# A change to a kernel

A Trainium2 kernel in raw Bass. Each change is traced through the code before it is run; then its result is given, and at the end why.

## The inputs

The reference program's inputs, by name, type and shape:

~~~text
x: float32 [8192, 64]
adj: float32 [8192, 8192]
L0_gnn_weight: float32 [64, 64]
L1_gnn_W1: float32 [64, 64]
L1_gnn_wih1: float32 [192, 64]
L1_gnn_whh1: float32 [192, 64]
L1_gnn_bih1: float32 [192]
L1_gnn_bhh1: float32 [192]
L1_gnn_W2: float32 [64, 64]
L1_gnn_wih2: float32 [192, 64]
L1_gnn_whh2: float32 [192, 64]
L1_gnn_bih2: float32 [192]
L1_gnn_bhh2: float32 [192]
~~~

## The kernel

This version passes the check below.

~~~python
from collections import Counter
from contextlib import ExitStack
import numpy as np
import concourse.bass as bass
from concourse import mybir
from concourse.alu_op_type import AluOpType as ALU
N, C = 8192, 64
P = 128
B = 512
NB = N // B
KT = B // P
EPS = 1e-5
G = 3 * C
SLOTS = 13
BANKS = 4
HOLDS = 5
SUMS = 3
SQUARE = 32
LAST = 2 * NB - 1
BACKS = 4
WEIGHTS_LOAD, WEIGHTS_ROW = 150, 8
FIRST = ((15, 16), (12, 15), (8, 12), (0, 8))
US = {"double": 3.46, "single": 1.74, "block": 2.49, "landing": 2.2, "project": 0.6, "turn": 0.6, "gates": 1.55,
      "back": 0.45, "flush": 0.75, "norm": 3.6, "root": 0.5, "h": 0.8, "turned": 2.6, "lay": 0.6, "laid": 3.8, "unturn": 0.6, "spread": 3.8, "rest": 30.0, "reset": 0.5, "argument": 0.95,
      "update": 0.95, "keep": 0.95, "tanh": 0.5, "state": 0.95, "y3": 0.5, "halves": 1.0, "hop": 0.2, "begin": 9.0, "inputs": 8.0}
NEVER = 1e9
PRODUCTS = {"A1": (1,), "D1": (1, 2), "B": (2,), "D3": (3, 2), "A3": (3,)}
class Plan:
    def __init__(self):
        self.order = {"pe": [], "dve": [], "act": []}
        self.uses, self.loads, self.groups, self.gates = [], [], [], []
        self.free = {"pe": US["begin"], "dve": 0.0, "act": 0.0}
        self.bank_free = [0.0] * BANKS
        self.slot_free = [0.0] * SLOTS
        self.slot_loads = [0] * SLOTS
        self.slot_last = [None] * SLOTS
        self.dma = US["inputs"]
        self.gates_free = 0.0
        self.issued = self.stated = 0
        self.known = {2: {}, 3: {}}
        self.held = {}
        self.joins = {}
        self.left = Counter({(p, r): NB for p in (1, 2, 3) for r in range(NB)})
        self.coming, self.steps, self.number = [], [], 0
        self.run()
    def later(self, at, engine, stage, arg, us, then=None):
        self.number += 1
        self.coming.append((at, self.number, engine, stage, arg, us, then))
        self.coming.sort(key=lambda x: x[:2])
    def advance(self, upto):
        while self.coming and self.coming[0][0] <= upto:
            at, _, engine, stage, arg, us, then = self.coming.pop(0)
            end = max(at, self.free[engine]) + us
            self.free[engine] = end
            self.order[engine].append((stage, arg))
            if then:
                then(end + US["hop"])
    def step(self, at, stage, arg):
        self.number += 1
        self.steps.append((at, self.number, stage, arg))
    def ended(self, product, row, at):
        if product == 1:
            self.step(at, "project", row)
        else:
            self.joined(self.gates.index((product, row)), at, 1 + (product == 2))
    def joined(self, e, at, parts):
        self.joins.setdefault(e, []).append(at)
        if len(self.joins[e]) == parts:
            self.step(max(self.joins[e]), "gates", e)
    def opened(self, e, at, free=True):
        self.known[3][self.gates[e][1]] = at
        if free:
            self.gates_free = at
    def do_step(self, at, stage, arg):
        self.order["pe"].append((stage, arg))
        self.free["pe"] = at + US[stage]
        after = self.free["pe"] + US["hop"]
        if stage == "project":
            def known(at):
                self.known[2][arg] = at
                self.later(at + US["rest"] * (arg == NB - 1), "dve", "lay", arg, US["lay"],
                           lambda at: self.later(at, "act", "laid", arg, US["laid"]))
            def h(at):
                self.later(at, "dve", "h", arg, US["h"], known)
            self.later(after, "dve", "norm", arg, US["norm"], lambda at: self.later(at, "act", "root", arg, US["root"], h))
        elif stage == "back":
            self.later(after, "act", "y3", arg, US["y3"], lambda at: self.opened(arg, at))
        else:
            self.issued += 1
            product, row = self.gates[arg]
            def state(at):
                self.stated += 1
                if product == 2:
                    self.later(at, "act", "halves", arg, US["halves"])
                    if sum(p == 2 for p, _ in self.gates[:arg]) < BACKS:
                        self.step(at, "back", arg)
                    else:
                        self.gates_free = at
                        self.later(at, "dve", "unturn", arg, US["unturn"], lambda at: self.later(
                            at, "act", "spread", arg, US["spread"], lambda at: self.opened(arg, at, free=False)))
            def update(at):
                done.append(at)
                self.gates_free = max(done) if product == 3 and len(done) == 2 else NEVER
                self.later(at, "dve", "keep", arg, US["keep"])
            def tanh(at):
                done.append(at)
                self.gates_free = max(done) if product == 3 and len(done) == 2 else NEVER
                self.later(at, "act", "tanh", arg, US["tanh"],
                           lambda at: arg != LAST - 1 and
                           self.later(at, "dve", "state", arg, US["state"] + 0.45 * (product == 3), state))
            done = []
            self.gates_free = NEVER
            self.later(after - 0.3, "act", "update", arg, US["update"], update)
            self.later(after - 0.5, "act", "reset", arg, US["reset"],
                       lambda at: self.later(at, "dve", "argument", arg, US["argument"], tanh))
    def close(self):
        if not self.groups or self.groups[-1]["closed"]:
            return
        g, group = len(self.groups) - 1, self.groups[-1]
        group["closed"] = True
        def flushed(at):
            self.bank_free[g % BANKS] = at
            for product, row in group["ends"]:
                self.ended(product, row, at)
        us = US["flush"] * (1 if group["kind"] == "D" and not group["ends"] else 2)
        self.later(self.free["pe"] + US["hop"], "dve", "flush", g, us, flushed)
    def ready(self, kind, row, k):
        second = self.known[2].get(k, NEVER) if kind in ("D1", "D3", "B") else 0.0
        third = self.known[3].get(k, NEVER) if kind in ("D3", "A3") else 0.0
        for p in PRODUCTS[kind]:
            if p > 1 and self.left[p, row] == 1 and (self.stated, self.issued)[p - 2] <= len(self.gates) - SUMS:
                return NEVER
        return max(second, third)
    def use(self, kind, row, k, hold):
        if not self.groups or self.groups[-1]["closed"] or (self.groups[-1]["kind"], self.groups[-1]["row"]) != (kind[0], row):
            self.close()
            self.advance(self.free["pe"])
            bank = len(self.groups) % BANKS
            while self.bank_free[bank] == NEVER:
                self.advance(self.coming[0][0])
            begin, self.bank_free[bank] = max(self.free["pe"], self.bank_free[bank]), NEVER
            self.groups.append({"kind": kind[0], "row": row, "products": PRODUCTS[kind], "closed": False, "ends": []})
        else:
            begin = self.free["pe"]
        group = self.groups[-1]
        if (row, k) in self.held:
            load = self.held.pop((row, k))
            first = False
            slot = self.loads[load]["slot"]
        else:
            slot = min(range(SLOTS), key=lambda s: (self.slot_free[s], s))
            self.dma = max(self.dma, self.slot_free[slot] + US["landing"]) + US["block"]
            begin = max(begin, self.dma + US["hop"])
            load = len(self.loads)
            first = True
            self.loads.append({"block": (row, k), "slot": slot, "turn": self.slot_loads[slot], "after": self.slot_last[slot]})
            self.slot_loads[slot] += 1
        for product in PRODUCTS[kind]:
            self.left[product, row] -= 1
            if not self.left[product, row]:
                group["ends"].append((product, row))
                if product > 1:
                    self.gates.append((product, row))
                    if product == 2:
                        def turned(at, e=len(self.gates) - 1):
                            self.later(at, "act", "turned", e, US["turned"], lambda at: self.joined(e, at, 2))
                        self.later(max(self.free["pe"], begin - US["hop"]), "dve", "turn", len(self.gates) - 1, US["turn"], turned)
        self.order["pe"].append(("use", len(self.uses)))
        self.uses.append({"kind": kind, "row": row, "k": k, "load": load, "first": first,
                          "group": len(self.groups) - 1, "opens": "last" not in group})
        group["last"] = len(self.uses) - 1
        self.slot_last[slot] = len(self.uses)
        self.free["pe"] = max(begin, self.free["pe"]) + US["double" if kind[0] == "D" else "single"]
        self.slot_free[slot] = NEVER if hold else self.free["pe"]
        if hold:
            self.held[row, k] = load
        if group["ends"]:
            self.close()
    def run(self):
        todo = []
        for r in range(NB):
            column = [("D1", i, r - 1) for i in range(r + 1, NB) if r]
            todo += column * (r <= 2) + [("A1", r, k) for k in range(NB - 1, r - 1, -1)] + [("D1", r, r - 1)] * (r > 0)
            todo += [("B", r, r)] + column * (r > 2)
        for r in range(NB - 1, -1, -1):
            todo += [("D3", r, k) for k in range(NB - 1, r, -1)]
            todo += [("A3", i, r + 1 + (r < 2)) for i in range(r + 1 + (r < 2), NB) if r != 1]
        todo += [("A3", i, k) for i in range(NB) for k in (1, 0) if k <= i]
        def due():
            found = [x for x in self.steps if x[0] <= self.free["pe"] and (x[2:] == ("gates", LAST) or x[2] != "gates" or self.gates_free <= self.free["pe"])]
            return min(found) if found else None
        while todo or self.coming or self.steps:
            now = self.free["pe"]
            self.advance(now)
            if step := due():
                self.steps.remove(step)
                self.do_step(now, *step[2:])
                continue
            if use := next((x for x in todo if self.ready(*x) <= now), None):
                todo.remove(use)
                self.use(*use, hold=use[0] == "A1" and use[1] == use[2])
                continue
            early = next((x for x in todo if x[0] == "D3" and self.ready("B", *x[1:]) <= now), None)
            if early:
                _, row, k = early
                todo.remove(early)
                todo.insert(next(n for n, x in enumerate(todo) if x[0] == "A3" and x[2] == k), ("A3", row, k))
                self.use("B", row, k, hold=len(self.held) < HOLDS)
                continue
            self.close()
            waits = [x[0] for x in self.steps] + [at for of in self.known.values() for at in of.values()]
            waits += [self.gates_free] + [x[0] for x in self.coming[:1]]
            self.free["pe"] = min((x for x in waits if now < x < NEVER), default=now)
def build(nc, blocks, x, consts_in_, staged_in, out):
    f32 = mybir.dt.float32
    ACT = mybir.ActivationFunctionType
    AX = mybir.AxisListType
    plan = Plan()
    USES, LOADS, GROUPS, GATES = plan.uses, plan.loads, plan.groups, plan.gates
    FIRST_LAYER = {e: sum(p == 2 for p, _ in GATES[:e]) for e, (product, _) in enumerate(GATES) if product == 2}
    HALVES = {GATES[e][1]: i + 1 for i, e in enumerate(arg for stage, arg in plan.order["act"] if stage == "halves")}
    STEPS_TO, steps = {}, 0
    for stage, e in plan.order["dve"]:
        if stage in ("argument", "keep", "state"):
            steps += 1
            STEPS_TO[stage, e] = steps
            steps += stage == "state" and GATES[e][0] == 3
    ctx = ExitStack()
    with ctx:
        def sb(name, shape, dt=f32):
            return ctx.enter_context(nc.sbuf_tensor(name, shape, dt))
        def pb(name, shape):
            return ctx.enter_context(nc.psum_tensor(name, shape, f32))
        def sem(name):
            return ctx.enter_context(nc.semaphore(name))
        raw = sb("raw", [P, SLOTS, KT, B])
        part = sb("part", [P, NB, B])
        x1w = sb("x1w", [P, NB * KT * C + 2 * C])
        x1 = x1w[:, :NB * KT * C].rearrange("p (b k c) -> p b k c", b=NB, k=KT)
        y13 = sb("y13", [P, NB, KT, C])
        y2 = sb("y2", [P, NB, KT, C])
        consts = sb("consts", [P, P + 2 * G])
        w0 = x1w[:, NB * KT * C:]
        ident = consts[:, :P]
        wc = [consts[:, P + i * G:P + (i + 1) * G] for i in range(2)]
        bias = sb("bias", [P, 2, 5])
        agg = sb("agg", [P, B // 2])
        mt_all = sb("mt", [P, SUMS, B])
        mt = [mt_all[:, i, :] for i in range(SUMS)]
        dev = sb("dev", [P, KT, C])
        yt = [sb(f"yt{i}", [P, KT, C]) for i in range(2)]
        sq = sb("sq", [P, KT, C])
        st = sb("st", [P, 5, KT])
        r = sb("r", [P, B // 2])
        z = [sb(f"z{i}", [P, B // 2]) for i in range(2)]
        z_off = [sb(f"z_off{i}", [P, B // 2]) for i in range(2)]
        zh = [sb(f"zh{i}", [P, B // 2]) for i in range(2)]
        n = [sb(f"n{i}", [P, B // 2]) for i in range(2)]
        h_new = sb("h_new", [P, B // 2])
        acc = pb("acc", [P, BANKS, B])
        ps = pb("ps", [P, 4, B])
        ps_r, ps_z = ps[:, 0, :B // 2], ps[:, 0, B // 2:]
        ps_nh = ps[:, 1, :B // 2]
        ps_ni = ps[:, 2, :B // 2]
        ps_y3 = ps[:, 3, B // 2:]
        ps_x = ps[:, 3, :B // 2]
        ps_f = ps[:, 0, :]
        SIDES = (slice(0, C), slice(C, P))
        def gate_banks(e):
            if e < LAST:
                return ps_r, ps_z, ps_nh, ps_ni
            return acc[:, 0, :B // 2], acc[:, 0, B // 2:], acc[:, 1, :B // 2], acc[:, 2, :B // 2]
        def r_of(e):
            return r[:, :] if e < LAST else yt[0][:, :, :].rearrange("p k c -> p (k c)")
        SQUARES = [slice(i, i + SQUARE) for i in range(0, P, SQUARE)]
        def piece(ap, s):
            return ap.rearrange("p (c s n) -> p s c n", s=2, n=P)[:, s, :, :]
        def packed(ap):
            return ap.rearrange("p (c n) -> p c n", n=P)
        def rows_of(batch, first):
            lo, hi = FIRST[batch]
            return part[:, first:first + 4, :].rearrange("p a (k c) -> p (a k) c", c=C)[:, :(hi - lo) * KT, :]
        def x_rows(batch):
            lo, hi = FIRST[batch]
            return x1[:, lo:hi, :, :].rearrange("p a k c -> p (a k) c")
        def y1_rows(batch):
            lo, hi = FIRST[batch]
            return y13[:, lo:hi, :, :].rearrange("p a k c -> p (a k) c")
        def stat(batch, i):
            lo, hi = FIRST[batch]
            at = (batch * 5 + i) * 32
            return part[:, 8:10, :].rearrange("p a b -> p (a b)")[:, at:at + (hi - lo) * KT]
        def spread(batch, i):
            lo, hi = FIRST[batch]
            return stat(batch, i).unsqueeze(2).to_broadcast([P, (hi - lo) * KT, C])
        staged = mt_all[:, :, :].rearrange("p a b -> p (a b)")[:, :8 * C + 12]
        fold_l = staged[:C, :2 * C].rearrange("p (l c) -> p l c", l=2)
        fold_r = staged[:C, 2 * C:8 * C].rearrange("p (l c) -> p l c", l=2)
        bias_raw = staged[:, 8 * C:].rearrange("p (l c) -> p l c", l=2)
        loaded = [sem(f"loaded{s}") for s in range(SLOTS)]
        used = sem("used")
        flush_half = sem("flush_half")
        flushed = sem("flushed")
        x_in = [sem(f"x_in{b}") for b in range(len(FIRST))]
        consts_in = sem("consts_in")
        zeroed = sem("zeroed")
        table_in = sem("table_in")
        bias_step = sem("bias_step")
        folded = sem("folded")
        weights_ready = sem("weights_ready")
        y1_step = sem("y1_step")
        y1_dev = sem("y1_dev")
        y1_sq = sem("y1_sq")
        y1_var = sem("y1_var")
        y1_std = sem("y1_std")
        y1_inv = sem("y1_inv")
        y1_ready = sem("y1_ready")
        e1_agg = sem("e1_agg")
        e1_out = sem("e1_out")
        e1_step = sem("e1_step")
        e1_var = sem("e1_var")
        e1_std = sem("e1_std")
        e1_inv = sem("e1_inv")
        y2_ready = sem("y2_ready")
        x_lay = sem("x_lay")
        x_laid = sem("x_laid")
        g_turn = sem("g_turn")
        g_turned = sem("g_turned")
        g_sum = sem("g_sum")
        g_reset = sem("g_reset")
        g_new = sem("g_new")
        g_r = sem("g_r")
        g_z = sem("g_z")
        g_step = sem("g_step")
        g_arg = sem("g_arg")
        g_n = sem("g_n")
        g_state = sem("g_state")
        g_back = sem("g_back")
        g_halves = sem("g_halves")
        y3_ready = sem("y3_ready")
        g_pool = sem("g_pool")
        g_last = sem("g_last")
        stored = sem("stored")
        block = ctx.enter_context(nc.Block())
        CONSTS = 2
        @block.sync
        def _(sp):
            for b, (lo, hi) in enumerate(FIRST):
                end = hi * KT * C if b else NB * KT * C + 2 * C
                sp.dma_start(x1w[:, lo * KT * C:end], x[:, lo * KT * C:end]).then_inc(x_in[b], 16)
            for i, load in enumerate(LOADS):
                if i == WEIGHTS_LOAD:
                    sp.dma_start(staged, staged_in).then_inc(consts_in, 16)
                    sp.dma_start(consts[:, :], consts_in_).then_inc(consts_in, 16)
                row, k = load["block"]
                slot = load["slot"]
                if load["after"] is not None:
                    sp.wait_ge(used, load["after"])
                sp.dma_start(raw[:, slot, :, :].rearrange("p k b -> p (k b)"), blocks[row, k, :, :])\
                    .then_inc(loaded[slot], 16)
            for product, row in GATES:
                if product == 3:
                    e = GATES.index((product, row))
                    if e == LAST:
                        sp.wait_ge(g_last, 1)
                    else:
                        sp.wait_ge(g_state, e + 1)
                    sp.dma_start(out[row, :, :], x1[:, row, :, :]).then_inc(stored, 16)
            sp.wait_ge(stored, 16 * NB)
        @block.scalar
        def _(act):
            act.wait_ge(zeroed, 1)
            nc.scalar.activation(st[:, 1, :], st[:, 0, :], ACT.Sqrt).then_inc(table_in, 1)
            def y1_square(b):
                act.wait_ge(y1_dev, b + 1)
                nc.scalar.activation(rows_of(b, 4), rows_of(b, 0), ACT.Square).then_inc(y1_sq, 1)
            def y1_root(b):
                act.wait_ge(y1_var, b + 1)
                nc.scalar.activation(stat(b, 3), stat(b, 2), ACT.Sqrt).then_inc(y1_std, 1)
            for b in range(len(FIRST)):
                y1_square(b)
                y1_root(b)
            def root(row):
                act.wait_ge(e1_var, row + 1)
                nc.scalar.activation(st[:, 3, :], st[:, 2, :], ACT.Sqrt).then_inc(e1_std, 1)
            def turned(e):
                act.wait_ge(g_turn, FIRST_LAYER[e] + 1)
                if e >= SUMS:
                    act.wait_ge(g_state, e - SUMS + 1)
                of = yt[FIRST_LAYER[e] % 2][:, :, :].rearrange("p k (h f) -> p k h f", f=SQUARE)
                to = mt[e % SUMS][:C, :].rearrange("p (k n) -> p k n", k=KT)
                for h in range(C // SQUARE):
                    for at in SQUARES:
                        last = nc.scalar.copy(to[SQUARES[h], :, at], of[at, :, h, :])
                last.then_inc(g_turned, 1)
            def laid(row):
                act.wait_ge(x_lay, row + 1)
                of = sq[:, :, :].rearrange("p (c s) (h f) -> p s h c f", s=2, f=SQUARE)
                to = x1[:, row, :, :].rearrange("p k c -> p (k c)").rearrange("p (c n) -> p c n", n=P)
                for s in range(2):
                    for h in range(C // SQUARE):
                        for at in SQUARES:
                            last = nc.scalar.copy(to[SQUARES[2 * s + h], :, at], of[at, s, h, :, :])
                last.then_inc(x_laid, 1)
            def reset(e):
                act.wait_ge(g_reset, e + 1)
                if e and e < LAST:
                    act.wait_ge(g_arg, e)
                nc.scalar.activation(r_of(e), gate_banks(e)[0], ACT.Sigmoid, bias=bias[:, GATES[e][0] - 2, 0:1]).then_inc(g_r, 1)
            def update(e):
                layer = GATES[e][0] - 2
                act.wait_ge(g_reset, e + 1)
                if e >= 2:
                    act.wait_ge(g_state, e - 1)
                ps_z = gate_banks(e)[1]
                nc.scalar.activation(z[e % 2][:, :], ps_z, ACT.Sigmoid, bias=bias[:, layer, 1:2])
                nc.scalar.activation(z_off[e % 2][:, :], ps_z, ACT.Sigmoid, bias=bias[:, layer, 2:3], scale=-1.0).then_inc(g_z, 1)
            def tanh(e):
                act.wait_ge(g_arg, e + 1)
                nc.scalar.activation(n[e % 2][:, :], n[e % 2][:, :], ACT.Tanh, bias=bias[:, GATES[e][0] - 2, 3:4])\
                    .then_inc(g_n, 1)
            def y3(e):
                act.wait_ge(g_back, FIRST_LAYER[e] + 1)
                nc.scalar.activation(y13[:, GATES[e][1], :, :].rearrange("p k c -> p (k c)"), ps_y3, ACT.Relu)\
                    .then_inc(y3_ready, 1)
            def spread(e):
                act.wait_ge(g_back, FIRST_LAYER[e] + 1)
                of = sq[:, :, :].rearrange("p k c -> p (k c)").rearrange("p (c q f) -> p q c f", c=KT // 2, f=SQUARE)
                to = y13[:, GATES[e][1], :, :].rearrange("p (c s) (h f) -> p s h c f", s=2, f=SQUARE)
                for s in range(2):
                    for h in range(C // SQUARE):
                        for q, at in enumerate(SQUARES):
                            last = nc.scalar.activation(to[at, s, h, :, :], of[SQUARES[2 * s + h], q, :, :], ACT.Relu)
                last.then_inc(y3_ready, 1)
            def halves_of_state(e):
                act.wait_ge(g_state, e + 1)
                for s, side in enumerate(SIDES):
                    last = nc.scalar.activation(piece(part[C:, GATES[e][1], :], s), packed(h_new[side, :]), ACT.Relu)
                last.then_inc(g_halves, 1)
            for stage, arg in plan.order["act"]:
                if stage == "root":
                    root(arg)
                elif stage == "laid":
                    laid(arg)
                elif stage == "turned":
                    turned(arg)
                elif stage == "reset":
                    reset(arg)
                elif stage == "update":
                    update(arg)
                elif stage == "tanh":
                    tanh(arg)
                elif stage == "y3":
                    y3(arg)
                elif stage == "spread":
                    spread(arg)
                elif stage == "halves":
                    halves_of_state(arg)
        @block.vector
        def _(dve):
            nc.vector.memset(st[:, 0, :], 1.0).then_inc(zeroed, 1)
            Y1_STEPS = 3
            def y1_first(b):
                dve.wait_ge(x_in[b], 16)
                nc.vector.tensor_reduce(stat(b, 0), x_rows(b), AX.X, ALU.add).then_inc(y1_step, 1)
                dve.wait_ge(y1_step, Y1_STEPS * b + 1)
                nc.vector.tensor_scalar(stat(b, 1), stat(b, 0), -1.0 / C, None, ALU.mult).then_inc(y1_step, 1)
                dve.wait_ge(y1_step, Y1_STEPS * b + 2)
                if b:
                    dve.wait_ge(y1_ready, b)
                nc.vector.tensor_tensor(rows_of(b, 0), x_rows(b), spread(b, 1), ALU.add).then_inc(y1_dev, 1)
                dve.wait_ge(y1_sq, b + 1)
                nc.vector.tensor_reduce(stat(b, 0), rows_of(b, 4), AX.X, ALU.add).then_inc(y1_step, 1)
                dve.wait_ge(y1_step, Y1_STEPS * b + 3)
                nc.vector.tensor_scalar(stat(b, 2), stat(b, 0), 1.0 / C, EPS, ALU.mult, ALU.add).then_inc(y1_var, 1)
            def y1_second(b):
                dve.wait_ge(y1_std, b + 1)
                nc.vector.reciprocal(stat(b, 4), stat(b, 3)).then_inc(y1_inv, 1)
                dve.wait_ge(y1_inv, b + 1)
                nc.vector.scalar_tensor_tensor(out=y1_rows(b), in0=rows_of(b, 0), scalar=0.0, in1=spread(b, 4),
                                               op0=ALU.max, op1=ALU.mult).then_inc(y1_ready, 1)
            def weights():
                dve.wait_ge(consts_in, 16 * CONSTS)
                nc.vector.tensor_tensor(bias[:, :, 0:2], bias_raw[:, :, 0:2], bias_raw[:, :, 3:5], ALU.add).then_inc(bias_step, 1)
                nc.vector.tensor_copy(bias[:, :, 3:5], bias_raw[:, :, 2:6:3])
                dve.wait_ge(bias_step, 1)
                nc.vector.tensor_scalar(bias[:, :, 2:3], bias[:, :, 1:2], -1.0, None, ALU.mult)
                dve.wait_ge(folded, 1)
                nc.vector.tensor_copy(wc[0][C:, :], ps_f[C:, :G])
                nc.vector.tensor_copy(wc[1][:C, :], ps_f[:C, :G]).then_inc(weights_ready, 1)
            last_flush = {}
            touched = set()
            halves = Counter()
            def flush(g):
                group = GROUPS[g]
                row, bank = group["row"], acc[:, g % BANKS, :]
                dve.wait_ge(used, group["last"] + 1)
                if row in last_flush:
                    dve.wait_ge(flushed, last_flush[row])
                def target(product, side):
                    if (product, row) not in group["ends"]:
                        return part[side, row, :]
                    if product == 3:
                        return part[side, row, :]
                    e = GATES.index((product, row))
                    if e >= SUMS:
                        dve.wait_ge(g_state, e - SUMS + 1)
                    return mt[e % SUMS][side, :]
                def add(product, side):
                    if product == 1 and (1, row) in group["ends"]:
                        for s, to in enumerate(SIDES):
                            if (product, row) in touched:
                                last = nc.vector.tensor_tensor(packed(agg[to, :]), piece(bank[side, :], s),
                                                               piece(part[side, row, :], s), ALU.add)
                            else:
                                last = nc.vector.tensor_copy(packed(agg[to, :]), piece(bank[side, :], s))
                        return last
                    if (product, row) in touched:
                        return nc.vector.tensor_tensor(target(product, side), bank[side, :], part[side, row, :], ALU.add)
                    return nc.vector.tensor_copy(target(product, side), bank[side, :])
                def add_other(product, side, other):
                    if product == 1 and (1, row) in group["ends"]:
                        for s, to in enumerate(SIDES):
                            last = nc.vector.tensor_tensor(packed(agg[to, :]), piece(bank[other, :], s), packed(agg[to, :]), ALU.add)
                        return last
                    dst = target(product, side)
                    return nc.vector.tensor_tensor(dst, bank[other, :], dst, ALU.add)
                sides = {1: slice(0, C), 2: slice(C, P), 3: slice(0, C)}
                products = group["products"]
                fresh = [p for p in products if (p, row) not in touched]
                if len(products) == 2 and not group["ends"] and len(fresh) in (0, 2):
                    if fresh:
                        last = nc.vector.tensor_copy(part[:, row, :], bank)
                    else:
                        last = nc.vector.tensor_tensor(part[:, row, :], bank, part[:, row, :], ALU.add)
                elif len(products) == 2:
                    for p in products:
                        last = add(p, sides[p])
                else:
                    product, = products
                    side, other = (slice(0, C), slice(C, P))[::1 if product != 2 else -1]
                    halves[0] += 1
                    add(product, side).then_inc(flush_half, 1)
                    dve.wait_ge(flush_half, halves[0])
                    last = add_other(product, side, other)
                last.then_inc(flushed, 1)
                for p in products:
                    touched.add((p, row))
                for product, _ in group["ends"]:
                    dve.wait_ge(flushed, g + 1)
                    dve.sem_inc(e1_agg if product == 1 else g_sum, 1)
                last_flush[row] = g + 1
            E1_STEPS = 6
            def norm(row):
                def step(i, ins):
                    ins.then_inc(e1_step, 1)
                    dve.wait_ge(e1_step, row * E1_STEPS + i)
                if row == 0:
                    dve.wait_ge(table_in, 1)
                dve.wait_ge(e1_out, row + 1)
                x_row = x1[:, row, :, :].rearrange("p k f -> p (k f)")
                step(1, nc.vector.tensor_tensor(x_row, x_row, ps_x, ALU.add))
                step(2, nc.vector.tensor_reduce(st[:, 0, :], x1[:, row, :, :], AX.X, ALU.add))
                step(3, nc.vector.tensor_scalar(st[:, 1, :], st[:, 0, :], -1.0 / C, None, ALU.mult))
                step(4, nc.vector.tensor_tensor(dev[:, :, :], x1[:, row, :, :],
                                                st[:, 1, :].unsqueeze(2).to_broadcast([P, KT, C]), ALU.add))
                if row:
                    dve.wait_ge(x_laid, row)
                step(5, nc.vector.tensor_tensor(sq[:, :, :], dev[:, :, :], dev[:, :, :], ALU.mult))
                step(6, nc.vector.tensor_reduce(st[:, 0, :], sq[:, :, :], AX.X, ALU.add))
                nc.vector.tensor_scalar(st[:, 2, :], st[:, 0, :], 1.0 / C, EPS, ALU.mult, ALU.add).then_inc(e1_var, 1)
            def h(row):
                dve.wait_ge(e1_std, row + 1)
                nc.vector.reciprocal(st[:, 4, :], st[:, 3, :]).then_inc(e1_inv, 1)
                dve.wait_ge(e1_inv, row + 1)
                nc.vector.scalar_tensor_tensor(out=y2[:, row, :, :], in0=dev[:, :, :], scalar=0.0,
                                               in1=st[:, 4, :].unsqueeze(2).to_broadcast([P, KT, C]),
                                               op0=ALU.max, op1=ALU.mult).then_inc(y2_ready, 1)
            def lay(row):
                dve.wait_ge(y2_ready, row + 1)
                nc.vector.transpose(sq[:, :, :].rearrange("p k c -> p (k c)"),
                                    x1[:, row, :, :].rearrange("p k c -> p (k c)")).then_inc(x_lay, 1)
            def turn(e):
                dve.wait_ge(y2_ready, GATES[e][1] + 1)
                if FIRST_LAYER[e] >= 2:
                    dve.wait_ge(g_turned, FIRST_LAYER[e] - 1)
                nc.vector.transpose(yt[FIRST_LAYER[e] % 2][:, :, :].rearrange("p k c -> p (k c)"),
                                    y2[:, GATES[e][1], :, :].rearrange("p k c -> p (k c)")).then_inc(g_turn, 1)
            def unturn(e):
                dve.wait_ge(g_state, e + 1)
                dve.wait_ge(x_laid, NB)
                dve.wait_ge(y3_ready, FIRST_LAYER[e])
                nc.vector.transpose(sq[:, :, :].rearrange("p k c -> p (k c)"), h_new[:, :]).then_inc(g_back, 1)
            def argument(e):
                bias_nh = bias[:, GATES[e][0] - 2, 4:5]
                dve.wait_ge(g_r, e + 1)
                dve.wait_ge(g_new, e + 1)
                if e >= 2:
                    dve.wait_ge(g_state, e - 1)
                nc.vector.scalar_tensor_tensor(out=n[e % 2][:, :], in0=gate_banks(e)[2], scalar=bias_nh, in1=r_of(e),
                                               op0=ALU.add, op1=ALU.mult).then_inc(g_step, 1)
                dve.wait_ge(g_step, STEPS_TO["argument", e])
                nc.vector.tensor_tensor(n[e % 2][:, :], n[e % 2][:, :], gate_banks(e)[3], ALU.add).then_inc(g_arg, 1)
            def keep(e):
                product, row = GATES[e]
                dve.wait_ge(g_z, e + 1)
                if product == 2:
                    old = mt[e % SUMS][:C, :]
                    dve.wait_ge(g_turned, FIRST_LAYER[e] + 1)
                else:
                    old = part[C:, row, :]
                    dve.wait_ge(g_halves, HALVES[row])
                if e >= 2:
                    dve.wait_ge(g_state, e - 1)
                for s, side in enumerate(SIDES):
                    last = nc.vector.tensor_tensor(packed(zh[e % 2][side, :]), packed(z[e % 2][side, :]), piece(old, s), ALU.mult)
                last.then_inc(g_step, 1)
            def state(e):
                product, row = GATES[e]
                dve.wait_ge(g_n, e + 1)
                nc.vector.tensor_tensor(n[e % 2][:, :], n[e % 2][:, :], z_off[e % 2][:, :], ALU.mult).then_inc(g_step, 1)
                dve.wait_ge(g_step, STEPS_TO["state", e])
                if e and GATES[e - 1][0] == 2:
                    dve.wait_ge(g_back, FIRST_LAYER[e - 1] + 1)
                    dve.wait_ge(g_halves, HALVES[GATES[e - 1][1]])
                last = nc.vector.tensor_tensor(h_new[:, :], n[e % 2][:, :], zh[e % 2][:, :], ALU.add)
                if product == 2:
                    last.then_inc(g_state, 1)
                else:
                    last.then_inc(g_step, 1)
                    dve.wait_ge(g_step, STEPS_TO["state", e] + 1)
                    dve.wait_ge(x_laid, row + 1)
                    x_row = x1[:, row, :, :].rearrange("p k c -> p (k c)")
                    nc.vector.scalar_tensor_tensor(out=x_row, in0=h_new[:, :], scalar=0.0, in1=x_row,
                                                   op0=ALU.max, op1=ALU.add).then_inc(g_last if e == LAST else g_state, 1)
            for b in range(len(FIRST)):
                y1_first(b)
                y1_second(b)
            for stage, arg in plan.order["dve"]:
                if stage == "flush":
                    flush(arg)
                elif stage == "norm":
                    norm(arg)
                elif stage == "h":
                    h(arg)
                    if arg == WEIGHTS_ROW:
                        weights()
                elif stage == "lay":
                    lay(arg)
                elif stage == "turn":
                    turn(arg)
                elif stage == "unturn":
                    unturn(arg)
                elif stage == "argument":
                    argument(arg)
                elif stage == "keep":
                    keep(arg)
                elif stage == "state":
                    state(arg)
        @block.gpsimd
        def _(pool):
            e = LAST - 1
            row = GATES[e][1]
            new, x_row = n[e % 2][:, :], x1[:, row, :, :].rearrange("p k c -> p (k c)")
            pool.wait_ge(g_n, e + 1)
            pool.wait_ge(g_z, e + 1)
            nc.gpsimd.tensor_tensor(new, new, z_off[e % 2][:, :], ALU.mult).then_inc(g_pool, 1)
            pool.wait_ge(g_pool, 1)
            pool.wait_ge(g_step, STEPS_TO["keep", e])
            nc.gpsimd.tensor_tensor(new, new, zh[e % 2][:, :], ALU.add).then_inc(g_pool, 1)
            pool.wait_ge(g_pool, 2)
            nc.gpsimd.tensor_scalar(new, new, 0.0, None, ALU.max).then_inc(g_pool, 1)
            pool.wait_ge(g_pool, 3)
            pool.wait_ge(y2_ready, row + 1)
            nc.gpsimd.tensor_tensor(x_row, x_row, new, ALU.add).then_inc(g_state, 1)
        @block.tensor
        def _(pe):
            def fold():
                pe.wait_ge(consts_in, 16 * CONSTS)
                nc.tensor.matmul(ps_f[C:, :G], fold_l[:, 0, :], fold_r[:, 0, :], start=True, stop=True)
                nc.tensor.matmul(ps_f[:C, :G], fold_l[:, 1, :], fold_r[:, 1, :], start=True, stop=True)\
                    .then_inc(folded, 1)
            seen = {1: 0, 2: 0, 3: 0}
            def operand(product, k):
                if product == 1:
                    need = 1 + next(b for b, (lo, hi) in enumerate(FIRST) if lo <= k < hi)
                    ready = y1_ready
                elif product == 2:
                    need = k + 1
                    ready = y2_ready
                else:
                    need = 1 + [arg for stage, arg in plan.order["act"] if stage in ("y3", "spread")].index(GATES.index((2, k)))
                    ready = y3_ready
                if need > seen[product]:
                    pe.wait_ge(ready, need)
                    seen[product] = need
            def use(n):
                u = USES[n]
                g = u["group"]
                slot = LOADS[u["load"]]["slot"]
                products = PRODUCTS[u["kind"]]
                bank = acc[:, g % BANKS, :]
                opens, closes = u["opens"], GROUPS[g]["last"] == n
                for p in products:
                    operand(p, u["k"])
                if opens and g >= BANKS:
                    pe.wait_ge(flushed, g - BANKS + 1)
                if u["first"]:
                    pe.wait_ge(loaded[slot], 16 * (LOADS[u["load"]]["turn"] + 1))
                for kt in range(KT):
                    moving = raw[:, slot, kt, :]
                    if len(products) == 2:
                        for half, side in enumerate((slice(0, C), slice(C, P))):
                            last = nc.tensor.matmul(bank[side, :], (y13, y2)[half][:, u["k"], kt, :], moving,
                                                    start=opens and kt == 0, stop=closes and kt == KT - 1)
                    else:
                        half = 1 if products == (2,) else 0
                        side = slice(0, C) if kt % 2 == 0 else slice(C, P)
                        last = nc.tensor.matmul(bank[side, :], (y13, y2)[half][:, u["k"], kt, :], moving,
                                                start=opens and kt < 2, stop=closes and kt >= KT - 2)
                last.then_inc(used, 1)
            def project(row):
                pe.wait_ge(e1_agg, row + 1)
                if row == 0:
                    pe.wait_ge(x_in[0], 16)
                for i in range(KT // 2):
                    for side in SIDES:
                        last = nc.tensor.matmul(ps_x[side, i * P:(i + 1) * P], agg[:, i * P:(i + 1) * P][:, side], w0,
                                                start=True, stop=True)
                last.then_inc(e1_out, 1)
            def gates(e):
                product, row = GATES[e]
                if product == 2:
                    sums, w, of_sum, of_state = mt[e % SUMS], wc[0], SIDES[1], SIDES[0]
                    pe.wait_ge(g_turned, FIRST_LAYER[e] + 1)
                else:
                    sums, w, of_sum, of_state = part[:, row, :], wc[1], SIDES[0], SIDES[1]
                    pe.wait_ge(g_halves, HALVES[row])
                pe.wait_ge(g_sum, e + 1)
                if e == 0:
                    pe.wait_ge(weights_ready, 1)
                ps_r, ps_z, ps_nh, ps_ni = gate_banks(e)
                if e == LAST:
                    pe.wait_ge(flushed, len(GROUPS))
                elif e:
                    pe.wait_ge(g_arg, e)
                    pe.wait_ge(g_z, e)
                for s, side in enumerate(SIDES):
                    nc.tensor.matmul(packed(ps_r[side, :]), w[:, :C], piece(sums, s), start=True, stop=True)
                for s, side in enumerate(SIDES):
                    last = nc.tensor.matmul(packed(ps_z[side, :]), w[:, C:2 * C], piece(sums, s), start=True, stop=True)
                last.then_inc(g_reset, 1)
                for s, side in enumerate(SIDES):
                    for of, to in ((of_state, ps_nh), (of_sum, ps_ni)):
                        last = nc.tensor.matmul(packed(to[side, :]), w[of, 2 * C:], piece(sums[of, :], s), start=True, stop=True)
                last.then_inc(g_new, 1)
            def back(e):
                pe.wait_ge(g_state, e + 1)
                if FIRST_LAYER[e]:
                    pe.wait_ge(y3_ready, FIRST_LAYER[e])
                for c in range(KT // 2):
                    last = nc.tensor.transpose(ps_y3[:, c * P:(c + 1) * P], h_new[:, c * P:(c + 1) * P], ident)
                last.then_inc(g_back, 1)
            for stage, arg in plan.order["pe"]:
                if stage == "use":
                    use(arg)
                elif stage == "project":
                    project(arg)
                    if arg == WEIGHTS_ROW:
                        fold()
                elif stage == "gates":
                    gates(arg)
                elif stage == "back":
                    back(arg)
def kernel(x, adj, L0_gnn_weight, L1_gnn_W1, L1_gnn_wih1, L1_gnn_whh1, L1_gnn_bih1, L1_gnn_bhh1,
           L1_gnn_W2, L1_gnn_wih2, L1_gnn_whh2, L1_gnn_bih2, L1_gnn_bhh2):
    import concourse.bacc as bacc
    from concourse.bass_utils import run_bass_kernel_spmd
    def lay(a):
        return np.ascontiguousarray(np.asarray(a))
    def biases(bih, bhh):
        both = np.concatenate([np.asarray(bih).reshape(3, C), np.asarray(bhh).reshape(3, C)])
        return np.tile(both.T, (2, 1))
    consts = np.zeros((P, P + 2 * G), np.float32)
    consts[:, :P] = np.eye(P, dtype=np.float32)
    consts[:C, P:P + G] = np.asarray(L1_gnn_whh1).T
    consts[C:, P + G:] = np.asarray(L1_gnn_whh2).T
    staged = np.zeros((P, 8 * C + 12), np.float32)
    staged[:C, :C] = np.asarray(L1_gnn_W1).T
    staged[:C, C:2 * C] = np.asarray(L1_gnn_W2).T
    staged[:C, 2 * C:5 * C] = np.asarray(L1_gnn_wih1).T
    staged[:C, 5 * C:8 * C] = np.asarray(L1_gnn_wih2).T
    staged[:, 8 * C:8 * C + 6] = biases(L1_gnn_bih1, L1_gnn_bhh1)
    staged[:, 8 * C + 6:] = biases(L1_gnn_bih2, L1_gnn_bhh2)
    w0 = np.zeros((P, 2 * C), np.float32)
    w0[:C, :C] = w0[C:, C:] = np.asarray(L0_gnn_weight)
    blocks = lay(np.asarray(adj).reshape(NB, B, NB, KT, P).transpose(0, 2, 4, 3, 1)).reshape(NB, NB, P, KT * B)
    arrays = {
        "blocks": blocks,
        "x": lay(np.concatenate([np.asarray(x).reshape(NB, KT, P, C).transpose(2, 0, 1, 3).reshape(P, -1),
                                 w0], axis=1)),
        "consts": consts,
        "staged": staged,
    }
    nc = bacc.Bacc("TRN2", target_bir_lowering=False, num_devices=1)
    args = [nc.dram_tensor(f"in_{n}", a.shape, mybir.dt.from_np(a.dtype), kind="ExternalInput").ap()
            for n, a in arrays.items()]
    out = nc.dram_tensor("out_x", (NB, P, KT * C), mybir.dt.float32, kind="ExternalOutput").ap()
    build(nc, *args, out)
    r = run_bass_kernel_spmd(nc, [{f"in_{n}": a for n, a in arrays.items()}], core_ids=[0])
    got = r.results[0]["out_x"]
    return got.reshape(NB, 2, C, KT // 2, P).transpose(0, 3, 1, 4, 2).reshape(N, C)
~~~

## The check

Each version is built for the chip and then run in the instruction-level simulator with its race detector on. The run must end, and the outputs must be finite and agree with the reference within bounds. A version can fail by a data race, a semaphore race, a deadlock, NaN or inf, wrong values, a read of memory that it has not written, or a refusal by the build. The simulator fills memory that was never written with NaN and refuses most reads of bytes that still belong to an earlier tile.

## Change 1, to the kernel above

~~~diff
--- before.py
+++ after.py
@@ -43,6 +43,14 @@
         self.left = Counter({(p, r): NB for p in (1, 2, 3) for r in range(NB)})
         self.coming, self.steps, self.number = [], [], 0
         self.run()
+        self.close_ranks()
+    def close_ranks(self):
+        e = LAST
+        dve, act = self.order["dve"], self.order["act"]
+        self.order["dve"] = [x for x in dve if x[0] == "flush" or x[1] < e - 1] + [
+            ("argument", e - 1), ("argument", e), ("keep", e), ("state", e)]
+        self.order["act"] = [x for x in act if x[0] in ("root", "laid", "spread", "halves") or x[1] < e - 1] + [
+            ("reset", e - 1), ("update", e - 1), ("reset", e), ("tanh", e - 1), ("update", e), ("tanh", e)]
     def later(self, at, engine, stage, arg, us, then=None):
         self.number += 1
         self.coming.append((at, self.number, engine, stage, arg, us, then))
@@ -269,7 +277,7 @@
         def gate_banks(e):
             if e < LAST:
                 return ps_r, ps_z, ps_nh, ps_ni
-            return acc[:, 0, :B // 2], acc[:, 0, B // 2:], acc[:, 1, :B // 2], acc[:, 2, :B // 2]
+            return acc[:, 0, :B // 2], acc[:, 3, :B // 2], acc[:, 1, :B // 2], acc[:, 2, :B // 2]
         def r_of(e):
             return r[:, :] if e < LAST else yt[0][:, :, :].rearrange("p k c -> p (k c)")
         SQUARES = [slice(i, i + SQUARE) for i in range(0, P, SQUARE)]
@@ -339,6 +347,7 @@
         g_halves = sem("g_halves")
         y3_ready = sem("y3_ready")
         g_pool = sem("g_pool")
+        g_z_last = sem("g_z_last")
         g_last = sem("g_last")
         stored = sem("stored")
         block = ctx.enter_context(nc.Block())
@@ -409,7 +418,10 @@
                 nc.scalar.activation(r_of(e), gate_banks(e)[0], ACT.Sigmoid, bias=bias[:, GATES[e][0] - 2, 0:1]).then_inc(g_r, 1)
             def update(e):
                 layer = GATES[e][0] - 2
-                act.wait_ge(g_reset, e + 1)
+                if e == LAST:
+                    act.wait_ge(g_z_last, 1)
+                else:
+                    act.wait_ge(g_reset, e + 1)
                 if e >= 2:
                     act.wait_ge(g_state, e - 1)
                 ps_z = gate_banks(e)[1]
@@ -662,15 +674,22 @@
             e = LAST - 1
             row = GATES[e][1]
             new, x_row = n[e % 2][:, :], x1[:, row, :, :].rearrange("p k c -> p (k c)")
+            old = yt[1][:, :, :].rearrange("p k c -> p (k c)")
+            pool.wait_ge(g_turned, NB)
+            pool.wait_ge(g_halves, HALVES[row])
+            for s, side in enumerate(SIDES):
+                nc.gpsimd.tensor_copy(packed(old[side, :]), piece(part[C:, row, :], s)).then_inc(g_pool, 1)
+            pool.wait_ge(g_pool, 2)
+            pool.wait_ge(g_z, e + 1)
+            pool.wait_ge(g_state, e - 1)
+            nc.gpsimd.tensor_tensor(zh[e % 2][:, :], z[e % 2][:, :], old, ALU.mult).then_inc(g_pool, 1)
             pool.wait_ge(g_n, e + 1)
-            pool.wait_ge(g_z, e + 1)
             nc.gpsimd.tensor_tensor(new, new, z_off[e % 2][:, :], ALU.mult).then_inc(g_pool, 1)
-            pool.wait_ge(g_pool, 1)
-            pool.wait_ge(g_step, STEPS_TO["keep", e])
+            pool.wait_ge(g_pool, 4)
             nc.gpsimd.tensor_tensor(new, new, zh[e % 2][:, :], ALU.add).then_inc(g_pool, 1)
-            pool.wait_ge(g_pool, 2)
+            pool.wait_ge(g_pool, 5)
             nc.gpsimd.tensor_scalar(new, new, 0.0, None, ALU.max).then_inc(g_pool, 1)
-            pool.wait_ge(g_pool, 3)
+            pool.wait_ge(g_pool, 6)
             pool.wait_ge(y2_ready, row + 1)
             nc.gpsimd.tensor_tensor(x_row, x_row, new, ALU.add).then_inc(g_state, 1)
         @block.tensor
@@ -745,15 +764,27 @@
                 elif e:
                     pe.wait_ge(g_arg, e)
                     pe.wait_ge(g_z, e)
-                for s, side in enumerate(SIDES):
-                    nc.tensor.matmul(packed(ps_r[side, :]), w[:, :C], piece(sums, s), start=True, stop=True)
-                for s, side in enumerate(SIDES):
-                    last = nc.tensor.matmul(packed(ps_z[side, :]), w[:, C:2 * C], piece(sums, s), start=True, stop=True)
-                last.then_inc(g_reset, 1)
-                for s, side in enumerate(SIDES):
-                    for of, to in ((of_state, ps_nh), (of_sum, ps_ni)):
-                        last = nc.tensor.matmul(packed(to[side, :]), w[of, 2 * C:], piece(sums[of, :], s), start=True, stop=True)
-                last.then_inc(g_new, 1)
+                def reset():
+                    for s, side in enumerate(SIDES):
+                        last = nc.tensor.matmul(packed(ps_r[side, :]), w[:, :C], piece(sums, s), start=True, stop=True)
+                    return last
+                def update():
+                    for s, side in enumerate(SIDES):
+                        last = nc.tensor.matmul(packed(ps_z[side, :]), w[:, C:2 * C], piece(sums, s), start=True, stop=True)
+                    return last
+                def new():
+                    for s, side in enumerate(SIDES):
+                        for of, to in ((of_state, ps_nh), (of_sum, ps_ni)):
+                            last = nc.tensor.matmul(packed(to[side, :]), w[of, 2 * C:], piece(sums[of, :], s), start=True, stop=True)
+                    return last
+                if e == LAST:
+                    reset().then_inc(g_reset, 1)
+                    new().then_inc(g_new, 1)
+                    update().then_inc(g_z_last, 1)
+                else:
+                    reset()
+                    update().then_inc(g_reset, 1)
+                    new().then_inc(g_new, 1)
             def back(e):
                 pe.wait_ge(g_state, e + 1)
                 if FIRST_LAYER[e]:
~~~

### Trace

1. The hunks in order.
 - `close_ranks`: rewrites `order["dve"]` and `order["act"]` for gates 30 and 31 (LAST = 31).
 - `gate_banks(31)`: z moves from the second half of acc bank 0 to acc bank 3.
 - `g_z_last`: a new semaphore.
 - ACT `update`: for gate 31 it waits on `g_z_last` in place of `g_reset`.
 - Pool: copies the old state into `yt[1]`, forms `zh[0]` itself, and renumbers `g_pool` to 2, 4, 5, 6.
 - PE `gates`: split into reset, update and new; gate 31 runs reset, new, update.

2. Which gates are 30 and 31? Every product-3 row needs column k = 0, hence y3 of row 0. That is the last product-2 row to end, since D3 runs rows 15 down to 0. So gates 0..15 are product 2 and 16..31 are product 3. Gate 30 uses the buffers at index 0, gate 31 those at index 1.

3. What does the filter drop? On DVE, norm, h and lay carry rows below 16, turn and unturn carry gates below 16, and flushes are all kept. Only argument(30), keep(30), argument(31), keep(31) and state(31) leave; all but keep(30) are appended again. On ACT only reset, update and tanh of 30 and 31 leave, and all six return. state(30) was never on DVE (`arg != LAST - 1`). HALVES and the y3/spread index in `operand` come from lists whose relative order is unchanged.

4. Do the step counts still fit? `STEPS_TO` is built after `close_ranks`, because that runs inside `Plan.__init__`. keep(30) is neither counted nor run. After state(29), with a count of S including its second increment, argument(30) gives S+1, argument(31) S+2, keep(31) S+3, state(31) S+4. The instructions increment `g_step` in just that order, and state(31) then waits for S+5 after its own second increment. Pool's old wait on `STEPS_TO["keep", e]`, which would now be a missing key, is removed. The numbers agree.

5. Can the new order deadlock? All flushes now precede argument(30). A flush waits on `used`, so the question is whether a PE use can wait for gate 30 or 31. Uses need y3, y2, loads and earlier flushes only. gates(30) waits for `g_arg` 30 and `g_z` 30, which come from gate 29; its DVE entries keep their place among the flushes. gates(31) waits for `flushed` at len(GROUPS), with no wait on argument(30).
 The tail on ACT: reset(30) and update(30) need `g_reset` 31 and `g_state` 29; reset(31) needs `g_reset` 32 from PE; tanh(30) needs `g_arg` 31. argument(30) needs `g_r` 31, `g_new` 31 and `g_state` 29, none of them behind reset(31). argument(31) needs `g_r` 32, `g_new` 32 and `g_state` 30, the last from state(29), earlier on DVE. update(31) needs `g_z_last` 1 and `g_state` 30; keep(31) needs `g_z` 32; tanh(31) needs `g_arg` 32; state(31) needs `g_n` 32. The chain ends at `g_last`, and no cycle appears.

6. Do PSUM banks collide in gate 31? PE writes bank 0 (reset), banks 1 and 2 (new), then bank 3 (z). reset(31) on ACT reads bank 0 after `g_reset` 32 while PE is in banks 1 to 3. argument(31) on DVE reads banks 1 and 2 after `g_new` 32, while PE may write bank 3. update(31) reads bank 3 after `g_z_last`. The Trainium skill states that two engines on one bank and quadrant collide; had z stayed in bank 0, PE would write it during ACT's read, but it moved. The earlier flush reads of all four acc banks end before `flushed` reaches len(GROUPS).

7. Gate 30 still uses the ps banks: reset and z share bank 0, and `update().then_inc(g_reset, 1)` fires after both. PE's matmuls start and complete in program order, by the skill, so the one increment covers both outputs. This is the previous protocol.

8. Is `yt[1]` free for Pool? Its last writer is the sixteenth turn and its last reader the sixteenth turned; `pool.wait_ge(g_turned, NB)` waits for 16. reset(31) writes `yt[0]`, another tensor. The copy's source, `part[C:, row, :]`, is final after `g_halves` reaches HALVES[row]. Product-3 flushes write only partitions 0..63, and the full-width D3 flushes come before product 2 of that row ends.

9. Are the Pool operands legal? Everything is SBUF fp32. `piece(part[C:, row, :], s)` is [64, 2, 128] and so is `packed(old[side, :])`. The s = 0 copy goes from partitions 64..127 to 0..63. Could this be refused? A unary copy at another start partition keeps each operand's partition in dim 0. The skill does not say that Pool forbids it, and it does describe Pool instructions reading partitions another core wrote. Some doubt remains here. The following multiply has all operands on 128 partitions starting at 0.

10. Pool's internal order: the skill warns that consecutive Pool instructions are no barrier between Q7 cores. The copies raise `g_pool` to 2, and the multiply waits for 2. The zh multiply and the `z_off` multiply touch different outputs and bring it to 4; the add waits for 4, since it needs both. Then 5 and 6 gate max and the x add. Each threshold needs every earlier increment, so overlap of the pairs is harmless.

11. `zh[0]`: its last reader is state(28), and `pool.wait_ge(g_state, e - 1)` is 29, covering states 0..28. `z[0]` and `z_off[0]` are ready at `g_z` 31, and gate 31 writes index 1, so nobody overwrites them. `n[0]` is read after `g_n` 31.

12. Can Pool's `g_state` increment stand in for state(29)'s in a wait for 30? Pool's comes after `g_n` 31, so after tanh(30), after argument(30), which now follows state(29) on the strict-FIFO DVE. It is number 31. `g_z_last` has a single increment and a single wait.

13. Index-1 buffers: update(31) and argument(31) wait for `g_state` 30, so state(29) has finished with z, z_off, zh and n. The x row of gate 30 is written by laid; unturn earlier on DVE waits `x_laid` for all 16 rows, and argument(30), hence `g_n`, follows it. `r` is read by argument(30) while reset(31) writes `yt[0]`, so there is no overwrite.

14. Weighing: no order, count or bank fails. The riskiest access is Pool's partition-shifting copy into `yt[1]`, whose reuse is closed by `pool.wait_ge(g_turned, NB)`; its legality is the residual doubt. The forecast is a pass.

Verdict before the run: it passes the check (chance of passing: 84 in 100).

### Result

The version passed the check.

## Why change 1 passed

A near version failed with a data race:

~~~text
PsumBankConflict: PSUM bank conflict (core 0): Activation READ(acc) and the earlier PE WRITE(acc) both use PSUM bank 0, partitions 0-31, and nothing orders them: the earlier instruction is PE instruction #3401 and engine Activation is only synchronized with PE instructions through #3396.
Prior Instruction I-9137 :  PE Matmult out=[dt.float32@acc_set+256:[[2048, 64], [1, 256]]] in=[dt.float32@part_set+7680:[[8192, 128], [256, 2], [1, 128]], dt.float32@consts_set+384:[[512, 128], [1, 64]]] start_tensor_calc=True stop_tensor_calc=True tile_size=(128, 64) tile_position=(0, 0) 
[cut]
~~~

From that version to this one:

~~~diff
--- before.py
+++ after.py
@@ -278,5 +278,5 @@
             if e < LAST:
                 return ps_r, ps_z, ps_nh, ps_ni
-            return acc[:, 0, :B // 2], acc[:, 0, B // 2:], acc[:, 1, :B // 2], acc[:, 2, :B // 2]
+            return acc[:, 0, :B // 2], acc[:, 3, :B // 2], acc[:, 1, :B // 2], acc[:, 2, :B // 2]
         def r_of(e):
             return r[:, :] if e < LAST else yt[0][:, :, :].rearrange("p k c -> p (k c)")
~~~

The easiest place to break is PSUM bank 0 of `acc` at gate 31. There `reset().then_inc(g_reset, 1)` now releases ACT after only the reset products, and PE goes on to `new()` and `update()`. ACT's `reset(31)` reads `acc[:, 0, :B // 2]` in that time. The version holds because z lies at `acc[:, 3, :B // 2]`, so PE's remaining writes go to banks 1, 2 and 3. ACT reads bank 3 only after `g_z_last`.

The near version kept z at `acc[:, 0, B // 2:]`. Its message names a PE write to `acc_set+256`, which is that half, and an ACT read of bank 0. ACT is synchronised through #3396. Two reset matmuls are followed by four of `new()`, so with #3396 as the second reset matmul the first z matmul is #3401, as printed. The second instruction is cut off, but the reader is the reset sigmoid: on ACT only `reset(31)` and `update(31)` read `acc`, and `update(31)` first waits for `g_z_last`, which follows #3401.

The deciding rule is stated by the message and by the Trainium skill's PSUM page: two engines on one bank and quadrant need ordering, even at disjoint columns. In the kernel before the change the same bank layout was safe, because `last.then_inc(g_reset, 1)` stood on the last z matmul.

The trace in hindsight. The forecast was right, and step 6 decided it: it gave the bank of each write and said what would follow "had z stayed in bank 0", which the near run bears out.

Step 5 is false where it says "reset(30) and update(30) need `g_reset` 31 and `g_state` 29": `reset` has no `g_state` wait; `reset(30)` waits for `g_reset` 31 and `g_arg` 30. The latter comes from argument(29), so no cycle follows. Its "Uses need y3, y2, loads and earlier flushes only" leaves out `y1_ready`, on which the A1 and D1 uses wait; that comes from DVE's first batches, so it adds no cycle either.

Step 2 did not show that row 0 ends last; its split still holds, since each product-3 row needs all 16 rows of y3. Step 12 leans on "strict-FIFO" queue order for completion; the simulator accepts it, the chip is not run. The pass settles step 9's doubt about the Pool copy for the builder and simulator only.

To carry over. When a semaphore increment is moved ahead of later matmuls, list the PSUM bank of each of those matmuls against the bank that the released engine reads; disjoint columns of one bank do not suffice.
